# A change to a kernel

A Trainium2 kernel in raw Bass. Each change is traced through the code before it is run; then its result is given, and at the end why.

## The inputs

From the reference program:

~~~python
kernel_name = 'mk_decoder_postln_d1_seqx_r8_41d2c4'
~~~

The reference program's inputs, by name, type and shape:

~~~text
x: float32 [32, 64, 512]
ctx_4096: float32 [32, 64, 512]
L0_attn_Wq: float32 [512, 4096]
L0_attn_Wk: float32 [512, 1024]
L0_attn_Wv: float32 [512, 1024]
L0_attn_Wo: float32 [4096, 512]
L0_attn_bo: float32 [512]
L0_xattn_Wq: float32 [64, 64]
L0_xattn_bq: float32 [64]
L0_xattn_Wk: float32 [64, 64]
L0_xattn_bk: float32 [64]
L0_xattn_Wv: float32 [64, 64]
L0_xattn_bv: float32 [64]
L0_xattn_Wo: float32 [64, 64]
L0_xattn_bo: float32 [64]
L0_ffn_weight: float32 [512, 512]
L0_ffn_bias: float32 [512]
L0_ffn_gate_w: float32 [8, 512]
L0_ffn_in_channel_scale: float32 [8, 512]
L0_ffn_out_channel_scale: float32 [8, 512]
~~~

## The kernel

This version passes the check below. Parts that the changes do not touch are left out, as marked.

~~~python
from contextlib import ExitStack
import concourse.bass as bass
import numpy as np
from concourse import mybir
ALU = mybir.AluOpType
ACT = mybir.ActivationFunctionType
AX_X = mybir.AxisListType.X
F32 = mybir.dt.float32
F32R = mybir.dt.float32r
P = 128
BANK = 512
B, T, C = 32, 64, 512
TOKENS = B * T
G, REP, D = 8, 4, 128
KT = C // P
CHUNK = 512
CHUNKS = TOKENS // CHUNK
PAIRS = CHUNK // P
TILES = TOKENS // P
GCOLS = (REP + 2) * D
KQCOLS = (REP + 1) * D
VGROUPS = C // D
XH, LH = 8, 64
E = 8
PART = 32
PARTS = 3 * PART
EPS = 1e-5
ATTN_SCALE = float(D) ** -0.5
CROSS_SCALE = float(LH) ** -0.5
MASKED = -1e38
ROPE_TILES = REP + 1
V_PRODUCTS = TILES * (G // VGROUPS)
V_LATE = 4
COS, SIN, MASK, IDENT, CONSTS = 0, T, 2 * T, 3 * T, 3 * T + P
BANK_PROJ, BANK_SCORE, BANK_TURN, BANK_ACC = 0, 2, 4, 6
BANK_V, BANK_K, BANK_Q, BANK_XS, BANK_Y, BANK_CROSS = 0, 2, 0, 2, 4, 4
BANK_ROUTE, BANK_X2, BANK_SIGN, BANK_IN, BANK_LOGIT, BANK_OUT = 6, 4, 7, 6, 7, 6
HALF = KT * LH
IDLE = 12
BEFORE_SCALE_OUT = {14: 3, 15: 3}
BEFORE_SIGN_PRODUCT = {12: 2, 13: 3, 14: 2, 15: 4}
BEFORE_SCALE_IN = {15: 1}
def decoder_layer(nc, x, ctx, wqkv, wo, attn_bo, consts, x_wq, x_bq, x_wk, x_bk, x_wv, x_bv,
                  x_wo, x_bo, f_w, f_bias, f_gate, f_in, f_out, out):
    outer = ExitStack()
    with outer:
        def sem(name):
            return outer.enter_context(nc.semaphore(name))
        def sb(stack, name, shape, dt=F32):
            return stack.enter_context(nc.sbuf_tensor(name, shape, dt))
        ps = outer.enter_context(nc.psum_tensor("ps", [P, 8, BANK], F32))
# ... lines 52 to 71 left out
        w_low = sb(one, "w_low", [P, KT, KQCOLS], F32R)
        wo_high = sb(one, "wo_high", [P, REP, C], F32R)
        wo_low = sb(one, "wo_low", [P, REP, C], F32R)
        stage = sb(one, "stage", [P, KT, KQCOLS])
        q_rot = sb(one, "q_rot", [P, 2, 8, 2, T])
# ... lines 77 to 79 left out
        prob = sb(one, "prob", [P, 16, T])
        pt = sb(one, "pt", [P, PAIRS, 2, 2 * P], F32R)
        v_raw = sb(one, "v_raw", [P, 2, PAIRS, 2, D])
        v_spare = sb(one, "v_spare", [P, 2, VGROUPS * D])
        v_high = sb(one, "v_high", [P, PAIRS, 2, D], F32R)
        v_low = sb(one, "v_low", [P, PAIRS, 2, D], F32R)
        o_high = sb(one, "o_high", [P, 2, REP, P], F32R)
        o_low = sb(one, "o_low", [P, 2, REP, P], F32R)
        row_max = sb(one, "row_max", [P, 16])
        row_sum = sb(one, "row_sum", [P, 16])
        row_inv = sb(one, "row_inv", [P, 16])
        v_all = nc.dram_tensor("v_all", (G // VGROUPS, CHUNKS, T, PAIRS, 2, VGROUPS, D), F32, kind="Internal").ap()
# ... lines 92 to 94 left out
        v_out = (v_spare[:, 0, :], v_spare[:, 1, :], v_late[:, 0, :], v_late[:, 1, :])
        stage_wo = stage[:, :, :].rearrange("p a b -> p (a b)")[:, 0:REP * C].rearrange("p (a b) -> p a b", a=REP)
        one.close()
        two = outer
# ... lines 99 to 165 left out
        BATCH = PAIRS
# ... lines 167 to 188 left out
        ALL = G * CHUNKS
        SMALL, BLOCKS, BIASES = 16 * 9, 16 * 10, 16 * 7
        def over_groups(iteration, finish):
            for g in range(G):
                for c in range(CHUNKS):
                    iteration(g * CHUNKS + c, g, c, g == 0 and c == 0, g == G - 1)
            finish(ALL)
        def live(t):
            return 0 <= t < TILES
        def segment(head):
            return (head % 2) * KT + head // 2
        def pair(bank):
            return ps[:, bank:bank + 2, 0:HALF].rearrange("p b (k o) -> p b k o", k=KT)
        def v_tile(i):
            return i // TILES, i % TILES
        def bank_v(i):
            return (BANK_PROJ + i % 2) if i < V_PRODUCTS - V_LATE else BANK_ACC + i % 2
        T2 = T // 2
        LAYOUT = ((slice(0, T), slice(0, T)), (slice(T, T + T2), slice(T + T2, P)),
                  (slice(T + T2, P), slice(T, T + T2)))
        def score_columns(b, j):
            return (b // 2) * 4 + 2 * j + b % 2
        xt = x.rearrange("(i p) c -> p i c", p=P)
        def load_piece(eng, tiles, k, done):
            rows, at = LAYOUT[k]
            eng.dma_start(resid[rows, tiles, :], xt[at, tiles, :]).then_inc(done, 16)
        @block.sync
        def _(sp):
            def load_wv(q, groups):
                for i in groups:
                    sp.dma_start(stage[:, :, i * D:(i + 1) * D], wqkv[q * VGROUPS + i, :, :, KQCOLS:GCOLS])\
                        .then_inc(wv_loaded[i], 16)
# ... lines 221 to 225 left out
            for k in range(3):
                load_piece(sp, slice(2, PAIRS), k, x_rest_loaded)
            for c in range(1, CHUNKS):
                for rows, at in LAYOUT:
                    sp.dma_start(resid[rows, c * PAIRS:(c + 1) * PAIRS, :],
                                 xt[at, c * PAIRS:(c + 1) * PAIRS, :]).then_inc(x_loaded[c], 16)
            def load_v(n):
                if n >= 2:
# ... lines 234 to 244 left out
            def load_wo(g):
                sp.wait_ge(w_low_done, ROPE_TILES * (g + 1))
                sp.dma_start(stage_wo, wo[g]).then_inc(wo_loaded, 16)
            def load_wqkv(g):
                if g:
                    sp.wait_ge(wo_low_done, g)
                    sp.wait_ge(wo_low_rest_done, g)
                else:
                    sp.wait_ge(wv_low_done, 2 * VGROUPS)
                sp.dma_start(stage[:, :, :], wqkv[g, :, :, 0:KQCOLS]).then_inc(wqkv_loaded, 16)
# ... lines 255 to 298 left out
            def load_ctx(t):
                if t >= 2:
                    sp.wait_ge(k_projected, t - 1)
                    sp.wait_ge(v_projected, t - 1)
                sp.dma_start(ctx_t[:, t % 2, :], ct[t]).then_inc(ctx_loaded[t % 2], 16)
            def store(t):
                sp.wait_ge(x3_done, t + 1)
                for rows, at in LAYOUT:
                    sp.dma_start(ot[t][at, :], final[rows, t % 2, :]).then_inc(stored[t % 2], 16)
# ... lines 308 to 325 left out
        def _(pe):
            mm = nc.tensor.matmul
            pe.wait_ge(const_loaded, 16)
            def idle_turns(count):
                for _ in range(count):
                    nc.tensor.transpose(ps[:, BANK_PROJ, 0:P], ident, ident)
            def idle_products(count):
                for _ in range(count):
                    mm(ps[:, BANK_XS, :], sign_w[:, 0, 0:P], sign_w[:, 0, :], start=True, stop=True)
            def turn_x(t):
                if t < 2:
                    pe.wait_ge(x_tile_loaded[t], 16 * len(LAYOUT))
                elif t == 2:
                    pe.wait_ge(x_rest_loaded, 16 * len(LAYOUT))
                elif t % PAIRS == 0:
                    pe.wait_ge(x_loaded[t // PAIRS], 16 * len(LAYOUT))
                if t >= 6:
                    pe.wait_ge(x_low_done, t - 5)
# ... lines 344 to 365 left out
            def values(i):
                if i >= 2:
                    pe.wait_ge(v_copied, i - 1)
                values_part(i, slice(0, VGROUPS))
            def project(j, c):
                acc = ps[:, BANK_PROJ + j % 2, :]
                cols = slice(j * D, (j + 1) * D)
                tok = slice(c * CHUNK, (c + 1) * CHUNK)
                for k in range(KT):
                    mm(acc, w_high[:, k, cols], x_high[:, k, tok], start=(k == 0), stop=False)
                    mm(acc, w_high[:, k, cols], x_low[:, k, tok], start=False, stop=False)
                    last = mm(acc, w_low[:, k, cols], x_high[:, k, tok], start=False, stop=(k == KT - 1))
                last.then_inc(projected, 1)
            def turn_probs(m, h):
                pe.wait_ge(normed, 2 * m + h + 1)
                for q in range(2):
                    for j in range(2):
                        seg = (2 * h + q) * 4 + 2 * j
                        last = nc.tensor.transpose(
                            ps[:, BANK_TURN + h, (2 * q + j) * P:(2 * q + j + 1) * P],
                            prob[:, seg:seg + 2, :].rearrange("p a b -> p (a b)"), ident)
                last.then_inc(pt_turned, 1)
            def mix(m, r):
                bank = (BANK_ACC, BANK_ACC + 1, BANK_TURN, BANK_TURN + 1)[r]
                pe.wait_ge(pt_low_done, 2 * m + r // 2 + 1)
                pe.wait_ge(v_low_done, m + 1)
                for b in range(2):
                    acc = ps[:, bank, b * 2 * P:(b + 1) * 2 * P]
                    mm(acc, v_high[:, r, b, :], pt[:, r, b, :], start=True, stop=False)
                    last = mm(acc, v_low[:, r, b, :], pt[:, r, b, :], start=False, stop=True)
                last.then_inc(mixed, 1)
            def out_project(m, r):
                pe.wait_ge(o_low_done, 4 * m + r + 1)
                if r >= 2:
                    pe.wait_ge(resid_added, 4 * m + r - 1)
                acc = ps[:, BANK_ACC + r % 2, :]
                for h in range(REP):
                    mm(acc, o_high[:, r % 2, h, :], wo_high[:, h, :], start=(h == 0), stop=False)
                    mm(acc, o_high[:, r % 2, h, :], wo_low[:, h, :], start=False, stop=False)
                    last = mm(acc, o_low[:, r % 2, h, :], wo_high[:, h, :], start=False, stop=(h == REP - 1))
                last.then_inc(out_projected, 1)
            def score(n, first):
                if not first:
                    pe.wait_ge(masked, 2 * n)
                for j in range(2):
                    pe.wait_ge(rotated, ROPE_TILES * n + 2 * j + 3)
                    for h in range(2):
                        for r in range(2 * h, 2 * h + 2):
                            for late in (1, 0):
                                for half in range(2):
                                    for b in range(2):
                                        at = late if b == 0 else 1 - late
                                        keys = slice(0, T) if late or first else slice(at * T2, at * T2 + T2)
                                        out_rows = slice(half * T + at * T2, half * T + at * T2 + T2)
                                        col = (score_columns(2 * r + b, j) % 8) * T
                                        tok = (2 * r + b) * T
                                        last = mm(ps[out_rows, BANK_SCORE + h, col + keys.start:col + keys.stop],
                                                  q_rot[:, j, 2 * r + b, half, at * T2:at * T2 + T2],
                                                  k_rot[:, tok + keys.start:tok + keys.stop], start=True, stop=True)
                        if j == 1:
                            last.then_inc(scored, 1)
            def attention_a(m):
                if m >= 1:
                    pe.wait_ge(o_low_done, 4 * m)
                for h in range(2):
                    turn_probs(m, h)
            turn_x(0)
            idle_turns(IDLE)
            values_part(0, slice(0, 2))
            turn_x(1)
            values_part(1, slice(0, 2))
            values_part(0, slice(2, VGROUPS))
            turn_x(2)
            values_part(1, slice(2, VGROUPS))
            turn_x(3)
            for i in range(2, V_PRODUCTS - V_LATE):
                values(i)
                if i + 2 < TILES:
                    turn_x(i + 2)
            def iteration(n, g, c, first, last_group):
                m = n - 1
                for j in range(ROPE_TILES):
                    if j < 2 and first:
                        pe.wait_ge(v_copied, V_PRODUCTS - V_LATE - 1 + j)
                    if j == 0 and not first:
                        pe.wait_ge(cos_done, ROPE_TILES * n)
                    if j >= 2:
                        pe.wait_ge(cos_done, ROPE_TILES * n + j - 1)
                    if c == 0:
                        pe.wait_ge(w_low_done, ROPE_TILES * g + j + 1)
                    project(j, c)
                    if j == 1 and not first:
                        attention_a(m)
                    if j == REP - 1 and not first:
                        if n == 1:
                            pe.wait_ge(v_copied, V_PRODUCTS)
                        else:
                            pe.wait_ge(resid_added, 4 * m)
                        mix(m, 0)
                if first:
                    for i in range(V_PRODUCTS - V_LATE, V_PRODUCTS - 2):
                        values(i)
                else:
                    if c == 0:
                        pe.wait_ge(wo_low_done, g)
                        pe.wait_ge(wo_low_rest_done, g)
                    if c == 1:
                        pe.wait_ge(wo_low_done, g + 1)
                        pe.wait_ge(wo_low_rest_done, g + 1)
                    for r in range(1, PAIRS):
                        mix(m, r)
                    out_project(m, 0)
                score(n, first)
                if first:
                    for i in range(V_PRODUCTS - 2, V_PRODUCTS):
                        values(i)
                if not first:
                    for r in range(1, PAIRS):
                        out_project(m, r)
            def halves(b):
                return slice(b * T, (b + 1) * T)
            def project_v(t):
                pe.wait_ge(ctx_loaded[t % 2], 16 * (t // 2) + 16)
                if t == 0:
                    pe.wait_ge(blocks_loaded, BLOCKS)
                pe.wait_ge(q_copied, t + 1)
                for b in range(2):
                    for h in range(2):
                        last = mm(ps[halves(h), BANK_V + b, 0:HALF], blocks[halves(b), 2, 0:T],
                                  ctx_t[halves(b), t % 2, h * HALF:(h + 1) * HALF], start=True, stop=True)
                last.then_inc(v_projected, 1)
            def project_k(t):
                pe.wait_ge(ctx_loaded[t % 2], 16 * (t // 2) + 16)
                if t == 0:
                    pe.wait_ge(blocks_loaded, BLOCKS)
                if t == 0:
                    pe.wait_ge(masked, 2 * ALL)
                if 1 <= t <= 2:
                    pe.wait_ge(x_shifted, t)
                for k in range(KT):
                    for b in range(2):
                        for h in range(2):
                            last = mm(ps[halves(h), BANK_K + b, k * T:(k + 1) * T],
                                      ctx_t[halves(b), t % 2, k * P + h * LH:k * P + (h + 1) * LH],
                                      blocks[halves(b), 1, 0:T], start=True, stop=True)
                last.then_inc(k_projected, 1)
            def project_q(t):
                pe.wait_ge(x1_done, t + 1)
                if t == 0:
                    pe.wait_ge(blocks_loaded, BLOCKS)
                if t == 0:
                    pe.wait_ge(cos_done, ROPE_TILES * ALL)
                if t >= 1:
                    pe.wait_ge(xv_copied, t)
                for k in range(KT):
                    for b in range(2):
                        for h in range(2):
                            last = mm(ps[halves(h), BANK_Q + b, k * T:(k + 1) * T],
                                      resid[halves(b), t, k * P + h * LH:k * P + (h + 1) * LH],
                                      blocks[halves(b), 0, 0:T], start=True, stop=True)
                last.then_inc(q_projected, 1)
            def score_x(t):
                pe.wait_ge(k_copied, t + 1)
                pe.wait_ge(q_copied, t + 1)
                for k in range(KT):
                    for h in range(2):
                        for b in range(2):
                            last = mm(ps[halves(b), BANK_XS + h, k * LH:(k + 1) * LH],
                                      xq_turn[halves(h), b, k, :], xk_turn[halves(h), b, k, :],
                                      start=True, stop=True)
                last.then_inc(x_scored, 1)
            def weigh(t):
                pe.wait_ge(x_normed, t + 1)
                if t == 0:
                    pe.wait_ge(pt_low_done, 2 * ALL)
                if t >= 1:
                    pe.wait_ge(sum2_done, t)
                for k in range(KT):
                    for b in range(2):
                        for h in range(2):
                            last = mm(ps[halves(h), BANK_Y + b, k * T:(k + 1) * T],
                                      xnorm[halves(b), segment(h * KT + k), :], blocks[halves(b), 3, 0:T],
                                      start=True, stop=True)
                last.then_inc(weighed, 1)
            def cross(t):
                pe.wait_ge(y_copied, t + 1)
                pe.wait_ge(xv_copied, t + 1)
                if t == 1:
                    pe.wait_ge(o_low_done, 4 * ALL)
                if t >= 1:
                    pe.wait_ge(x2_copied, t)
                for k in range(KT):
                    for h in range(2):
                        for b in range(2):
                            last = mm(ps[halves(b), BANK_CROSS + h, k * LH:(k + 1) * LH],
                                      y[halves(h), b, k, :], xv[halves(h), t % 3, b, k * LH:(k + 1) * LH],
                                      start=True, stop=True)
                last.then_inc(crossed, 1)
            def turn_x2(t):
                pe.wait_ge(x2_done, t + 1)
                if t == 0:
                    pe.wait_ge(o_low_done, 4 * ALL - 1)
                for k in range(KT):
                    last = nc.tensor.transpose(ps[:, BANK_X2, k * P:(k + 1) * P],
                                               x2[:, t % 2, k * P:(k + 1) * P], ident)
                last.then_inc(x2_turned, 1)
            def logits(t):
                pe.wait_ge(x2_copied, t + 1)
                if t == 0:
                    pe.wait_ge(small_loaded, SMALL)
                for k in range(KT):
                    last = mm(ps[:, BANK_LOGIT, 0:E], x2_turn[:, t % 2, k, :], gate_w[:, k, :],
                              start=(k == 0), stop=(k == KT - 1))
                last.then_inc(logits_done, 1)
            def route(t):
                pe.wait_ge(routed, t + 1)
                if t == 0:
                    pe.wait_ge(resid_added, 4 * ALL - 1)
                if t >= 1:
                    pe.wait_ge(out_scale_copied, t)
                nc.tensor.transpose(ps[0:PARTS, BANK_ROUTE, 0:P], routing[:, :].bitcast(F32), ident)\
                    .then_inc(routing_turned, 1)
            def scale_in(t):
                pe.wait_ge(routing_copied, t + 1)
                if t == 0:
                    pe.wait_ge(scales_ready, 1)
                for k in range(KT):
                    last = mm(ps[:, BANK_IN, k * P:(k + 1) * P], scales[:, 0, k * P:(k + 1) * P],
                              routing_turn[:, :], start=True, stop=True)
                last.then_inc(in_scaled, 1)
            def scale_out(t):
                pe.wait_ge(routing_copied, t + 1)
                if t == 0:
                    pe.wait_ge(scales_ready, 1)
                pe.wait_ge(u_done, t + 1)
                mm(ps[:, BANK_OUT, :], routing_turn[:, :], scales[:, 1, :], start=True, stop=True)\
                    .then_inc(out_scale_ready, 1)
# ... lines 603 to 615 left out
            def finish(n):
# ... lines 617 to 624 left out
                pe.wait_ge(resid_added, 4 * ALL - 4)
                mix(ALL - 1, 0)
                project_q(1)
                project_k(1)
                pe.wait_ge(resid_added, 4 * ALL - 4)
                mix(ALL - 1, 1)
                project_v(1)
                score_x(1)
# ... lines 633 to 640 left out
                pe.wait_ge(y_copied, 2)
                mix(ALL - 1, 2)
                mix(ALL - 1, 3)
                out_project(ALL - 1, 0)
                out_project(ALL - 1, 1)
# ... lines 646 to 692 left out
        def _(act):
            def copy(dst, src):
                return nc.scalar.activation(dst, src, ACT.Copy)
            def split_x_high(t):
                act.wait_ge(x_turned, t + 1)
                copy(x_high[:, :, t * P:(t + 1) * P],
                     ps[:, 2 + t % 6, :].rearrange("p (k t) -> p k t", k=KT)).then_inc(x_high_done, 1)
            def copy_values(i):
                act.wait_ge(v_product, i + 1)
                if i >= 4:
                    act.wait_ge(v_stored[i % 4], 32 * (i // 4))
                copy(v_out[i % 4], ps[:, bank_v(i), :]).then_inc(v_copied, 1)
            def store_values(i):
                q, t = v_tile(i)
                act.wait_ge(v_copied, i + 1)
                for b in range(2):
                    act.dma_start(v_all[q, t // PAIRS, :, t % PAIRS, b, :, :].rearrange("t g d -> t (g d)"),
                                  v_out[i % 4][b * T:(b + 1) * T, :]).then_inc(v_stored[i % 4], 16)
            def swap(n, c, j):
                slot, bank = (c + j) % 2, BANK_PROJ + j % 2
                act.wait_ge(projected, ROPE_TILES * n + j + 1)
                if ROPE_TILES * n + j >= 2:
                    act.wait_ge(rotated, ROPE_TILES * n + j - 1)
                copy(swapped[0:64, slot, :], ps[64:128, bank, :])
                copy(swapped[64:128, slot, :], ps[0:64, bank, :]).then_inc(swap_done, 1)
            def exponential(m):
                for h in range(2):
                    act.wait_ge(shifted, 2 * m + h + 1)
                    half = prob[:, 8 * h:8 * h + 8, :]
                    nc.scalar.activation(half, half, ACT.Exp, scale=ATTN_SCALE).then_inc(exp_done, 1)
            def turn_high(m, h):
                act.wait_ge(pt_turned, 2 * m + h + 1)
                if m >= 1:
                    act.wait_ge(mixed, 4 * m)
                for b in range(2):
                    rows = slice(b * T, (b + 1) * T)
                    last = copy(pt[rows, 2 * h:2 * h + 2, b, :],
                                ps[rows, BANK_TURN + h, :].rearrange("p (q j) -> p q j", q=2))
                last.then_inc(pt_high_done, 1)
            def mixed_high(m, r):
                bank = (BANK_ACC, BANK_ACC + 1, BANK_TURN, BANK_TURN + 1)[r]
                act.wait_ge(mixed, 4 * m + r + 1)
                if r >= 2 or m >= 1:
                    act.wait_ge(out_projected, 4 * m + r - 1)
                src = ps[:, bank, :].rearrange("p (b h t) -> p b h t", b=2, h=REP)
                dst = o_high[:, r % 2, :, :].rearrange("p h (b t) -> p b h t", b=2)
                copy(dst, src).then_inc(o_high_done, 1)
            def apply_norm(k, dst, src, done):
                nc.scalar.activation(dst, src, ACT.Identity, bias=offset[:, k:k + 1], scale=rstd[:, k:k + 1])\
                    .then_inc(done, 1)
            def apply_first(t):
                act.wait_ge(offset_done[0], t // BATCH + 1)
                nc.scalar.activation(resid[:, t, :], resid[:, t, :], ACT.Identity, bias=offset_1[:, t:t + 1],
                                     scale=rstd_1[:, t:t + 1]).then_inc(x1_done, 1)
            def apply_second(t):
                if t >= 2:
                    act.wait_ge(x2_turned, t - 1)
                    act.wait_ge(x2_biased_done, t - 1)
                act.wait_ge(offset_done[1], t + 1)
                apply_norm(1, x2[:, t % 2, :], xsum2[:, :], x2_done)
            def copy_scales():
                act.wait_ge(small_loaded, SMALL)
                act.wait_ge(scales_zeroed, 1)
                copy(scales[:, :, :], scales_raw[:, :, :]).then_inc(scales_high, 1)
            def copy_v(t):
                act.wait_ge(v_projected, t + 1)
                if t == 0:
                    act.wait_ge(bias_loaded, BIASES)
                if t >= 3:
                    act.wait_ge(crossed, t - 2)
                nc.scalar.activation(xv[:, t % 3, :, :], ps[:, BANK_V:BANK_V + 2, 0:HALF], ACT.Identity,
                                     bias=bias_cols[:, 0:1]).then_inc(xv_copied, 1)
            def x_exponential(t):
                act.wait_ge(x_shifted, t + 1)
                nc.scalar.activation(xprob[:, :, :], xprob[:, :, :], ACT.Exp, scale=CROSS_SCALE)\
                    .then_inc(x_exp_done, 1)
            def copy_y(t):
                act.wait_ge(weighed, t + 1)
                if t >= 1:
                    act.wait_ge(crossed, t)
                copy(y[:, :, :, :], pair(BANK_Y)).then_inc(y_copied, 1)
            def copy_x2(t):
                act.wait_ge(x2_turned, t + 1)
                if t >= 2:
                    act.wait_ge(u_done, t - 1)
                copy(x2_turn[:, t % 2, :, :], ps[:, BANK_X2, :].rearrange("p (k t) -> p k t", k=KT))\
                    .then_inc(x2_copied, 1)
            def route_exponential(t):
                act.wait_ge(r_max_done, t + 1)
                if t >= 1:
                    act.wait_ge(routed, t)
                nc.scalar.activation(r_exp[:, :], ps[:, BANK_LOGIT, 0:E], ACT.Exp, bias=r_max[:, 0:1],
                                     accum_out=r_sum[:, 0:1]).then_inc(r_exp_done, 1)
            def copy_route(t):
                act.wait_ge(routing_turned, t + 1)
                if t >= 1:
                    act.wait_ge(out_scale_ready, t)
                copy(routing_turn[:, :], ps[0:PARTS, BANK_ROUTE, 0:P]).then_inc(routing_copied, 1)
            def copy_out_scale(t):
                act.wait_ge(out_scale_ready, t + 1)
                if t >= 1:
                    act.wait_ge(scaled_done, t)
                copy(out_scale[:, :], ps[:, BANK_OUT, :]).then_inc(out_scale_copied, 1)
            def split_u(t):
                act.wait_ge(u_done, t + 1)
                if t >= 1:
                    act.wait_ge(signed_done, t)
                copy(u_high[:, :, :], u[:, :, :]).then_inc(u_high_done, 1)
            def apply_last(t):
                if t >= 2:
                    act.wait_ge(stored[t % 2], 16 * len(LAYOUT) * (t // 2))
                act.wait_ge(offset_done[2], t + 1)
                apply_norm(2, final[:, t % 2, :], xsum3[:, t % 2, :], x3_done)
# ... lines 806 to 816 left out
            def iteration(n, g, c, first, last_group):
                m = n - 1
                last_chunk = last_group and c == CHUNKS - 1
                swap(n, c, 0)
                for j in range(1, ROPE_TILES):
                    swap(n, c, j)
                    if j == 1 and not first:
                        turn_high(m, 0)
                        turn_high(m, 1)
                    if j == REP - 1 and not first:
                        mixed_high(m, 0)
                    if j == REP and not first:
                        mixed_high(m, 1)
                    if last_chunk:
# ... lines 831 to 849 left out
                if last_chunk:
                    for t in range(PAIRS, 2 * PAIRS):
                        apply_first(t)
            def finish(n):
# ... lines 854 to 894 left out
        def _(dve):
            v = nc.vector
            def low(dst, src, high):
                return v.tensor_tensor(dst, src, high, ALU.subtract)
            def split_w_high(g, n, j):
                cols = slice(j * D, (j + 1) * D)
                dve.wait_ge(wqkv_loaded, 16 * g + 16)
                dve.wait_ge(projected, ROPE_TILES * n + j + 1)
                v.tensor_copy(w_high[:, :, cols], stage[:, :, cols]).then_inc(w_high_done, 1)
            def split_wv_high(q, i):
                dve.wait_ge(wv_loaded[i], 16 * (q + 1))
                cols = slice(i * D, (i + 1) * D)
                v.tensor_copy(wv_high[q][:, :, cols], stage[:, :, cols]).then_inc(wv_high_done, 1)
            def split_wo_high(g, n):
                dve.wait_ge(wo_loaded, 16 * g + 16)
                if n is not None:
                    dve.wait_ge(out_projected, 4 * n)
                else:
                    dve.wait_ge(v_product, V_PRODUCTS)
                v.tensor_copy(wo_high[:, :, :], stage_wo).then_inc(wo_high_done, 1)
                if g:
                    dve.wait_ge(wo_high_done, g + 1)
                    low(wo_low[:, 2:REP, :], stage_wo[:, 2:REP, :], wo_high[:, 2:REP, :].bitcast(F32))\
                        .then_inc(wo_low_rest_done, 1)
            def split_first_wo_low(k):
                heads = slice(2 * k, 2 * k + 2)
                dve.wait_ge(wo_high_done, 1)
                low(wo_low[:, heads, :], stage_wo[:, heads, :], wo_high[:, heads, :].bitcast(F32))\
                    .then_inc((wo_low_done, wo_low_rest_done)[k], 1)
            def split_x_low(t):
                dve.wait_ge(x_high_done, t + 1)
                low(x_low[:, :, t * P:(t + 1) * P],
                    ps[:, 2 + t % 6, :].rearrange("p (k t) -> p k t", k=KT),
                    x_high[:, :, t * P:(t + 1) * P].bitcast(F32)).then_inc(x_low_done, 1)
            def split_first_w_high(j):
                cols = slice(j * D, (j + 1) * D)
                v.tensor_copy(w_high[:, :, cols], stage[:, :, cols]).then_inc(w_high_done, 1)
# ... lines 932 to 958 left out
            def times_cos(n, c, j):
                slot, bank = (c + j) % 2, BANK_PROJ + j % 2
                if n == 0 and j == 0:
                    dve.wait_ge(tables_set, 1)
                dve.wait_ge(swap_done, ROPE_TILES * n + j + 1)
                if ROPE_TILES * n + j >= 2:
                    dve.wait_ge(rotated, ROPE_TILES * n + j - 1)
                v.tensor_tensor(by_cos[:, slot, :].rearrange("p (b t) -> p b t", t=2 * T),
                                ps[:, bank, :].rearrange("p (b t) -> p b t", t=2 * T),
                                cos.unsqueeze(1).to_broadcast([P, 4, 2 * T]), ALU.mult).then_inc(cos_done, 1)
            def mask(m):
                for h in range(2):
                    dve.wait_ge(scored, 2 * m + h + 1)
                    if m >= 1:
                        dve.wait_ge(pt_turned, 2 * m)
                    v.tensor_tensor(prob[:, 8 * h:8 * h + 8, :].rearrange("p (a b) s -> p a (b s)", b=2),
                                    ps[:, BANK_SCORE + h, :].rearrange("p (a s) -> p a s", s=2 * T),
                                    causal.unsqueeze(1).to_broadcast([P, 4, 2 * T]), ALU.add).then_inc(masked, 1)
            def maxima(m):
                for h in range(2):
                    seg = slice(8 * h, 8 * h + 8)
                    dve.wait_ge(masked, 2 * m + h + 1)
                    v.tensor_reduce(row_max[:, seg], prob[:, seg, :], AX_X, ALU.max).then_inc(max_done, 1)
            def subtract_maxima(m):
                for h in range(2):
                    seg = slice(8 * h, 8 * h + 8)
                    dve.wait_ge(max_done, 2 * m + h + 1)
                    v.tensor_tensor(prob[:, seg, :], prob[:, seg, :],
                                    row_max[:, seg].unsqueeze(2).to_broadcast([P, 8, T]),
                                    ALU.subtract).then_inc(shifted, 1)
            def sums(m):
                for h in range(2):
                    seg = slice(8 * h, 8 * h + 8)
                    dve.wait_ge(exp_done, 2 * m + h + 1)
                    v.tensor_reduce(row_sum[:, seg], prob[:, seg, :], AX_X, ALU.add).then_inc(sum_done, 1)
                for h in range(2):
                    seg = slice(8 * h, 8 * h + 8)
                    dve.wait_ge(sum_done, 2 * m + h + 1)
                    v.reciprocal(row_inv[:, seg], row_sum[:, seg]).then_inc(inv_done, 1)
            def normalise_probs(m):
                for h in range(2):
                    seg = slice(8 * h, 8 * h + 8)
                    dve.wait_ge(inv_done, 2 * m + h + 1)
                    v.tensor_tensor(prob[:, seg, :], prob[:, seg, :],
                                    row_inv[:, seg].unsqueeze(2).to_broadcast([P, 8, T]),
                                    ALU.mult).then_inc(normed, 1)
            def turn_low(m, h):
                dve.wait_ge(pt_high_done, 2 * m + h + 1)
                for b in range(2):
                    rows, others = slice(b * T, (b + 1) * T), slice((1 - b) * T, (2 - b) * T)
                    last = low(pt[others, 2 * h:2 * h + 2, b, :],
                               ps[rows, BANK_TURN + h, :].rearrange("p (q j) -> p q j", q=2),
                               pt[rows, 2 * h:2 * h + 2, b, :].bitcast(F32))
                last.then_inc(pt_low_done, 1)
            def mixed_low(m, r):
                bank = (BANK_ACC, BANK_ACC + 1, BANK_TURN, BANK_TURN + 1)[r]
                dve.wait_ge(o_high_done, 4 * m + r + 1)
                perm = "p h (b t) -> p b h t"
                low(o_low[:, r % 2, :, :].rearrange(perm, b=2),
                    ps[:, bank, :].rearrange("p (b h t) -> p b h t", b=2, h=REP),
                    o_high[:, r % 2, :, :].bitcast(F32).rearrange(perm, b=2)).then_inc(o_low_done, 1)
            def add(m, c, r):
                dve.wait_ge(out_projected, 4 * m + r + 1)
                if m < CHUNKS:
                    dve.wait_ge(biased, PAIRS * m + r + 1)
                tile = resid[:, c * PAIRS + r, :]
                v.tensor_tensor(tile, ps[:, BANK_ACC + r % 2, :], tile, ALU.add).then_inc(resid_added, 1)
            def first_stats(t):
                dve.wait_ge(resid_added, 4 * (ALL - CHUNKS) + t + 1)
                v.bn_stats(stats_1[:, t, :], resid[:, t, :]).then_inc(norm_step[0], 1)
            def first_moments(t):
                dve.wait_ge(norm_step[0], 2 * t + 1)
                v.bn_aggr(moments_1[:, t, :], stats_1[:, t, :]).then_inc(norm_step[0], 1)
            def first_norm(t):
                first_stats(t)
                first_moments(t)
            def second_stats(t):
                dve.wait_ge(sum2_done, t + 1)
                if t >= 1:
                    dve.wait_ge(norm_step[1], 2 * t)
                v.bn_stats(stats[:, 1, :], xsum2[:, :]).then_inc(norm_step[1], 1)
            def second_moments(t):
                dve.wait_ge(norm_step[1], 2 * t + 1)
                if t >= 1:
                    dve.wait_ge(offset_done[1], t)
                v.bn_aggr(moments[:, 1, :], stats[:, 1, :]).then_inc(norm_step[1], 1)
            def last_stats(t):
                dve.wait_ge(sum3_done, t + 1)
                if t >= 1:
                    dve.wait_ge(norm_step[2], 2 * t)
                v.bn_stats(stats[:, 2, :], xsum3[:, t % 2, :]).then_inc(norm_step[2], 1)
            def last_moments(t):
                dve.wait_ge(norm_step[2], 2 * t + 1)
                if t >= 1:
                    dve.wait_ge(offset_done[2], t)
                v.bn_aggr(moments[:, 2, :], stats[:, 2, :]).then_inc(norm_step[2], 1)
            def with_bias(dst, bank, k):
                return v.tensor_tensor(dst, pair(bank),
                                       bias_rows[:, k:k + 1, :].unsqueeze(1).to_broadcast([P, 2, KT, T]), ALU.add)
            def copy_k(t):
                dve.wait_ge(k_projected, t + 1)
                if t == 0:
                    dve.wait_ge(bias_loaded, BIASES)
                if t >= 1:
                    dve.wait_ge(x_scored, t)
                with_bias(xk_turn[:, :, :, :], BANK_K, 1).then_inc(k_copied, 1)
            def copy_q(t):
                dve.wait_ge(q_projected, t + 1)
                if t == 0:
                    dve.wait_ge(bias_loaded, BIASES)
                if t >= 1:
                    dve.wait_ge(x_scored, t)
                with_bias(xq_turn[:, :, :, :], BANK_Q, 0).then_inc(q_copied, 1)
            def x_max_of(t):
                dve.wait_ge(x_scored, t + 1)
                scores = ps[:, BANK_XS:BANK_XS + 2, 0:HALF].rearrange("p a (h e) -> p a h e", e=LH)
                v.tensor_reduce(x_max[:, :].rearrange("p (a h) -> p a h", a=2), scores, AX_X, ALU.max)\
                    .then_inc(x_max_done, 1)
            def x_shift(t):
                scores = ps[:, BANK_XS:BANK_XS + 2, 0:HALF].rearrange("p a (h e) -> p a h e", e=LH)
                dve.wait_ge(x_max_done, t + 1)
                if t >= 1:
                    dve.wait_ge(x_normed, t)
                v.tensor_tensor(xprob[:, :, :].rearrange("p (a h) e -> p a h e", a=2), scores,
                                x_max[:, :].rearrange("p (a h) -> p a h", a=2).unsqueeze(3)
                                .to_broadcast([P, 2, KT, LH]), ALU.subtract).then_inc(x_shifted, 1)
            def x_sum_of(t):
                dve.wait_ge(x_exp_done, t + 1)
                v.tensor_reduce(x_sum[:, :], xprob[:, :, :], AX_X, ALU.add).then_inc(x_sum_done, 1)
            def x_inverse(t):
                dve.wait_ge(x_sum_done, t + 1)
                v.reciprocal(x_inv[:, :], x_sum[:, :]).then_inc(x_inv_done, 1)
            def add_cross(t):
                dve.wait_ge(crossed, t + 1)
                if t >= 1:
                    dve.wait_ge(x2_done, t)
                v.scalar_tensor_tensor(xsum2[:, :].rearrange("p (h l) -> p h l", h=2),
                                       ps[:, BANK_CROSS:BANK_CROSS + 2, 0:HALF], bias_cols[:, 1:2],
                                       resid[:, t, :].rearrange("p (h l) -> p h l", h=2),
                                       ALU.add, ALU.add).then_inc(sum2_done, 1)
            def route_max(t):
                dve.wait_ge(logits_done, t + 1)
                v.tensor_reduce(r_max[:, :], ps[:, BANK_LOGIT, 0:E], AX_X, ALU.max, negate=True)\
                    .then_inc(r_max_done, 1)
            def route_inverse(t):
                dve.wait_ge(r_exp_done, t + 1)
                v.reciprocal(r_inv[:, :], r_sum[:, :]).then_inc(r_inv_done, 1)
            def route_high(t):
                dve.wait_ge(r_inv_done, t + 1)
                if t == 0:
                    dve.wait_ge(routing_zeroed, 1)
                if t >= 1:
                    dve.wait_ge(routing_turned, t)
                high = routing[:, 0:2 * PART].rearrange("p (a e) -> p a e", a=2)[:, :, 0:E]
                v.tensor_scalar(high, r_exp[:, :].unsqueeze(1).to_broadcast([P, 2, E]), r_inv[:, 0:1], None,
                                ALU.mult).then_inc(routed_high, 1)
            def route_low(t):
                dve.wait_ge(routed_high, t + 1)
                v.scalar_tensor_tensor(routing[:, 2 * PART:2 * PART + E], r_exp[:, :], r_inv[:, 0:1],
                                       routing[:, 0:E].bitcast(F32), ALU.mult, ALU.subtract).then_inc(routed, 1)
            def scale_u(t):
                dve.wait_ge(in_scaled, t + 1)
                if t >= 1:
                    dve.wait_ge(u_low_done, t)
                v.tensor_tensor(u[:, :, :], ps[:, BANK_IN, :].rearrange("p (k t) -> p k t", k=KT),
                                x2_turn[:, t % 2, :, :], ALU.mult).then_inc(u_done, 1)
            def scale_signed(t):
                dve.wait_ge(signed_done, t + 1)
                dve.wait_ge(out_scale_copied, t + 1)
                if t >= 2:
                    dve.wait_ge(x3_done, t - 1)
                v.tensor_tensor(xsum3[:, t % 2, :], ps[:, BANK_SIGN, :], out_scale[:, :], ALU.mult)\
                    .then_inc(scaled_done, 1)
            def values_low(n, first):
                dve.wait_ge(v_high_done, n + 1)
                low(v_low[:, :, :, :], v_raw[:, n % 2, :, :, :], v_high[:, :, :, :].bitcast(F32))\
                    .then_inc(v_low_done, 1)
            def iteration(n, g, c, first, last_group):
                m, mc = n - 1, (c - 1) % CHUNKS
                last_chunk = last_group and c == CHUNKS - 1
                last_of_group = c == CHUNKS - 1 and not last_group
                hoisted = last_group and c >= 2
                times_cos(n, c, 0)
                if last_of_group:
                    split_w_high(g + 1, n, 0)
                times_cos(n, c, 1)
                if hoisted:
                    first_norm(c * PAIRS - 2 * PAIRS)
                if last_of_group:
                    split_w_high(g + 1, n, 1)
                if not first:
                    turn_low(m, 0)
                    turn_low(m, 1)
                if n == 1:
                    split_first_wo_low(0)
                for j in range(2, ROPE_TILES):
                    times_cos(n, c, j)
                    if last_of_group:
                        split_w_high(g + 1, n, j)
                    if hoisted:
                        first_norm(c * PAIRS - 2 * PAIRS + j - 1)
                    if j == REP - 1 and not first:
                        mixed_low(m, 0)
                    if j == REP and not first:
                        mixed_low(m, 1)
                    if n == 1 and j == 2:
                        split_first_wo_low(1)
                if first:
                    values_low(n, first)
                    mask(n)
                    maxima(n)
                    subtract_maxima(n)
                    sums(n)
                    normalise_probs(n)
                    split_wo_high(0, None)
                else:
                    add(m, mc, 0)
                    mixed_low(m, 2)
                    mask(n)
                    maxima(n)
                    add(m, mc, 1)
                    mixed_low(m, 3)
                    subtract_maxima(n)
                    values_low(n, first)
                if not first:
                    sums(n)
                    normalise_probs(n)
                if not first:
                    if last_chunk:
                        dve.wait_ge(bias_loaded, BIASES)
                    add(m, mc, 2)
                    add(m, mc, 3)
                if c == 0 and not first:
                    split_wo_high(g, n)
            def finish(n):
                first_stats(8)
                copy_q(0)
                copy_k(0)
                turn_low(ALL - 1, 0)
                x_max_of(0)
                first_stats(9)
                x_shift(0)
                first_moments(8)
                copy_q(1)
                x_sum_of(0)
                x_inverse(0)
                copy_k(1)
                turn_low(ALL - 1, 1)
                x_max_of(1)
                first_stats(10)
                x_shift(1)
                first_moments(9)
                copy_q(2)
                x_sum_of(1)
                x_inverse(1)
                copy_k(2)
                add_cross(0)
                second_stats(0)
                second_moments(0)
                x_max_of(2)
                mixed_low(ALL - 1, 0)
                first_stats(11)
                mixed_low(ALL - 1, 1)
                x_shift(2)
                add(ALL - 1, CHUNKS - 1, 0)
                mixed_low(ALL - 1, 2)
                add(ALL - 1, CHUNKS - 1, 1)
                mixed_low(ALL - 1, 3)
                first_moments(10)
                copy_q(3)
                x_sum_of(2)
                x_inverse(2)
                copy_k(3)
                add_cross(1)
                second_stats(1)
                route_max(0)
                second_moments(1)
                x_max_of(3)
                route_inverse(0)
                first_stats(12)
                route_high(0)
                x_shift(3)
                first_moments(11)
                route_low(0)
                add(ALL - 1, CHUNKS - 1, 2)
                copy_q(4)
                x_sum_of(3)
                add(ALL - 1, CHUNKS - 1, 3)
                scale_u(0)
                x_inverse(3)
                copy_k(4)
                add_cross(2)
                second_stats(2)
                route_max(1)
                second_moments(2)
                x_max_of(4)
                route_inverse(1)
                first_stats(13)
                route_high(1)
                x_shift(4)
            over_groups(iteration, finish)
            for s in range(6, TILES + 6):
# ... lines 1261 to 1298 left out
        def _(pool):
            gp = nc.gpsimd
            def split_w_low(g, j):
                cols = slice(j * D, (j + 1) * D)
                pool.wait_ge(w_high_done, ROPE_TILES * g + j + 1)
                gp.tensor_tensor(w_low[:, :, cols], stage[:, :, cols], w_high[:, :, cols].bitcast(F32),
                                 ALU.subtract).then_inc(w_low_done, 1)
            def split_wo_low(g):
                pool.wait_ge(wo_high_done, g + 1)
                gp.tensor_tensor(wo_low[:, 0:2, :], stage_wo[:, 0:2, :], wo_high[:, 0:2, :].bitcast(F32),
                                 ALU.subtract).then_inc(wo_low_done, 1)
            def rotate(n, c, j, first):
# ... lines 1311 to 1313 left out
                pairs = swapped[:, slot, :].rearrange("p (b t) -> p b t", t=2 * T)
                if first and j == 0:
                    pool.wait_ge(tables_set, 1)
                gp.tensor_tensor(pairs, pairs, sin.unsqueeze(1).to_broadcast([P, 4, 2 * T]), ALU.mult)\
                    .then_inc(sin_done, 1)
                pool.wait_ge(sin_done, ROPE_TILES * n + j + 1)
                pool.wait_ge(cos_done, ROPE_TILES * n + j + 1)
                if j == 0 and not first:
                    pool.wait_ge(scored, 2 * n)
                dst = k_rot[:, :].rearrange("p (b t) -> p b t", t=T) if j == 0 else \
# ... lines 1324 to 1326 left out
            def add_bias(c):
                if c == 0:
                    pool.wait_ge(x_turned, TILES)
                    pool.wait_ge(bo_loaded, 16)
                for t in range(c * PAIRS, (c + 1) * PAIRS):
                    gp.tensor_tensor(resid[:, t, :], resid[:, t, :], bo_row, ALU.add).then_inc(biased, 1)
            for k, value in enumerate((EPS, -0.5, -1.0)):
# ... lines 1334 to 1359 left out
            def iteration(n, g, c, first, last_group):
# ... lines 1361 to 1363 left out
                if 1 <= n <= CHUNKS:
                    add_bias(n - 1)
                if c == CHUNKS - 1 and not last_group:
                    for j in range(ROPE_TILES):
                        if j == 3:
                            pool.wait_ge(shifted, 2 * (n + 1))
                        split_w_low(g + 1, j)
                if c == 0 and not first:
                    split_wo_low(g)
                if last_group and c >= 2:
                    power_first(c - 2)
            over_groups(iteration, lambda n: None)
# ... lines 1376 to 1391 left out
            def power_second(t):
                if t >= 1:
                    pool.wait_ge(x2_done, t)
                power(1, t)
            def power_last(t):
                if t >= 1:
                    pool.wait_ge(x3_done, t)
                power(2, t)
            def x_normalise(t):
                pool.wait_ge(x_inv_done, t + 1)
                if t >= 1:
                    pool.wait_ge(weighed, t)
                gp.tensor_tensor(xnorm[:, :, :], xprob[:, :, :],
                                 x_inv[:, :].unsqueeze(2).to_broadcast([P, XH, LH]), ALU.mult).then_inc(x_normed, 1)
            def bias_x2(t):
                pool.wait_ge(x2_done, t + 1)
                if t >= 3:
                    pool.wait_ge(sum3_done, t - 2)
                gp.tensor_tensor(x2_biased[:, t % 3, :], x2[:, t % 2, :], fbias_row[:, :], ALU.add)\
                    .then_inc(x2_biased_done, 1)
            def add_last(t):
                pool.wait_ge(scaled_done, t + 1)
                pool.wait_ge(x2_biased_done, t + 1)
                gp.tensor_tensor(xsum3[:, t % 2, :], xsum3[:, t % 2, :], x2_biased[:, t % 3, :], ALU.add)\
                    .then_inc(sum3_done, 1)
            def u_rest(t):
                pool.wait_ge(u_high_done, t + 1)
                if t >= 1:
                    pool.wait_ge(signed_done, t)
                gp.tensor_tensor(u_low[:, :, :], u[:, :, :], u_high[:, :, :].bitcast(F32),
                                 ALU.subtract).then_inc(u_low_done, 1)
            def split_scales():
                pool.wait_ge(scales_high, 1)
                rows = slice(PART, PART + E)
                gp.tensor_tensor(scales[rows, :, :], scales_raw[rows, :, :], scales[rows, :, :].bitcast(F32),
                                 ALU.subtract).then_inc(scales_ready, 1)
            def sign_tile(k):
                if k:
                    pool.wait_ge(sign_step, 3 * k)
                gp.tensor_scalar(below[:, :], raw_w[:, k, :], 0.0, None, ALU.is_lt).then_inc(sign_step, 1)
                gp.tensor_scalar(raw_w[:, k, :], raw_w[:, k, :], 0.0, None, ALU.is_gt).then_inc(sign_step, 1)
                pool.wait_ge(sign_step, 3 * k + 2)
                gp.tensor_tensor(sign_w[:, k, :], raw_w[:, k, :], below[:, :], ALU.subtract).then_inc(sign_step, 1)
# ... lines 1435 to 1441 left out
            for s in range(9, TILES + 13):
# ... lines 1443 to 1448 left out
                if live(s - 11):
                    bias_x2(s - 11)
                if 8 <= s - 4 < TILES and (s - 4) % 4 == 0:
                    power_first((s - 4) // 4)
                if live(s - 13):
# ... lines 1454 to 1460 left out
def _shape_constants():
    freqs = (1.0 / np.float32(10000.0) ** (np.arange(0, D, 2, dtype=np.float32) / D)).astype(np.float32)
    angle = np.arange(T, dtype=np.float32)[None, :] * freqs[:, None]
    cos, sin = np.cos(angle).astype(np.float32), np.sin(angle).astype(np.float32)
    table = np.zeros((P, CONSTS), np.float32)
    table[:, COS:COS + T] = np.concatenate([cos, cos])
    table[:, SIN:SIN + T] = np.concatenate([-sin, sin])
    late = np.arange(T)[None, :] > (np.arange(P) % T)[:, None]
    table[:, MASK:MASK + T] = np.where(late, np.float32(MASKED), np.float32(0))
    table[:, IDENT:IDENT + P] = np.eye(P, dtype=np.float32)
    return table
def _halves(w, heads):
    return w.reshape(C, heads, D // 2, 2).transpose(0, 1, 3, 2).reshape(C, heads, D)
def kernel(**inputs):
# ... lines 1475 to 1477 left out
    wk = _halves(a["L0_attn_Wk"], G).reshape(C, G, 1, D)
    wq = _halves(a["L0_attn_Wq"], G * REP).reshape(C, G, REP, D)
    wv = a["L0_attn_Wv"].reshape(C, G, 1, D)
    wqkv = np.concatenate([wk, wq, wv], axis=2).reshape(KT, P, G, GCOLS).transpose(2, 1, 0, 3)
    wo = a["L0_attn_Wo"].reshape(G, REP, D, C).transpose(0, 2, 1, 3)
    arrays = {
        "x": a["x"].reshape(TOKENS, C), "ctx": a["ctx_4096"].reshape(TOKENS, C),
# ... lines 1485 to 1493 left out
    args = [nc.dram_tensor(k, v.shape, mybir.dt.from_np(v.dtype), kind="ExternalInput").ap()
            for k, v in arrays.items()]
    args.append(nc.dram_tensor("out", (TOKENS, C), F32, kind="ExternalOutput").ap())
# ... lines 1497 to 1500 left out
~~~

## The check

Each version is built for the chip and then run in the instruction-level simulator with its race detector on. The run must end, and the outputs must be finite and agree with the reference within bounds. A version can fail by a data race, a semaphore race, a deadlock, NaN or inf, wrong values, a read of memory that it has not written, or a refusal by the build. The simulator fills memory that was never written with NaN and refuses most reads of bytes that still belong to an earlier tile. The race detector takes semaphore waits and drains, with what follows from them, as order. Queue order serves between TensorE's matmuls and transposes, except in the row-tile case below; on another engine it does not order a compute instruction's write after an earlier compute instruction's read, whatever the distance. It also counts as data races, when nothing orders them, two engines on one PSUM bank and 32-partition quadrant, reads included; two matmuls from different row tiles of one tiling mode into one bank and quadrant; and two Pool instructions in which different Q7 cores both read or both write the same 16 partitions, the cores being counted from each operand's start partition. A wait on an engine's compute instruction covers its earlier compute instructions. Most reads of SBUF or PSUM bytes last written under another tensor's name are refused, padding included.

## Change 1, to the kernel above

~~~diff
--- before.py
+++ after.py
@@ -466,14 +466,14 @@
                     for i in range(V_PRODUCTS - V_LATE, V_PRODUCTS - 2):
                         values(i)
                 else:
+                    for r in range(1, PAIRS):
+                        mix(m, r)
                     if c == 0:
                         pe.wait_ge(wo_low_done, g)
                         pe.wait_ge(wo_low_rest_done, g)
                     if c == 1:
                         pe.wait_ge(wo_low_done, g + 1)
                         pe.wait_ge(wo_low_rest_done, g + 1)
-                    for r in range(1, PAIRS):
-                        mix(m, r)
                     out_project(m, 0)
                 score(n, first)
                 if first:
@@ -1149,8 +1149,6 @@
                 if not first:
                     turn_low(m, 0)
                     turn_low(m, 1)
-                if n == 1:
-                    split_first_wo_low(0)
                 for j in range(2, ROPE_TILES):
                     times_cos(n, c, j)
                     if last_of_group:
@@ -1161,8 +1159,8 @@
                         mixed_low(m, 0)
                     if j == REP and not first:
                         mixed_low(m, 1)
-                    if n == 1 and j == 2:
-                        split_first_wo_low(1)
+                    if n == 1 and j >= REP - 1:
+                        split_first_wo_low(j - REP + 1)
                 if first:
                     values_low(n, first)
                     mask(n)
~~~

### Trace

1. Hunks, in order.
   - PE `iteration`, `else` branch: `mix(m, 1..3)` (banks 7, 4, 5; semaphore `mixed`) moves ahead of the `wo_low_done` / `wo_low_rest_done` waits. `out_project(m, 0)` stays behind them.
   - DVE `iteration`: `split_first_wo_low(0)` after the `turn_low` pair is removed.
   - DVE j loop: the call at `j == 2` becomes `j >= REP - 1`, with index `j - REP + 1`. It touches `stage_wo`, `wo_high`, `wo_low` and the two semaphores.

2. Index check. REP = 4 and ROPE_TILES = 5, so j = 3 gives k = 0 (heads 0:2, `wo_low_done`) and j = 4 gives k = 1 (heads 2:4, `wo_low_rest_done`). Each part is written once, only at n == 1. Each call keeps its own `dve.wait_ge(wo_high_done, 1)`, and that increment comes from `split_wo_high(0, None)` at the end of n = 0. Coverage of `wo_low` is complete.

3. Does any mix need the moved waits for its operands? `mix` reads `v_high`, `v_low` and `pt`, never `wo_*`. It waits `pt_low_done, 2*m + r//2 + 1` and `v_low_done, m + 1`. At m = 0, r = 1 needs pt_low 1 (pairs 0 and 1); r = 2, 3 need 2. `turn_low` waits `pt_high_done`, so the ACT halves of `pt` are covered too. `values_low` waits `v_high_done`. The operands stand on their own waits.

4. Could the old waits have protected a bank that the mixes overwrite? Bank 7 at n = 1 last held late value products. `pe.wait_ge(v_copied, V_PRODUCTS)` comes before `mix(0, 0)`, earlier on this queue. For n >= 2, `resid_added, 4 * m` covers all four adds of m-1, including r = 3 on bank 7. Banks 4 and 5 hold turned probabilities; r = 2, 3 wait pt_low 2m+2, so both `turn_low` reads are over, and those followed ACT's reads. No bank depended on the moved waits.

5. Deadlock at n = 1? DVE now reaches split 0 only after `mixed_low(0, 0)`, and split 1 only after `mixed_low(0, 1)`. The latter needs o_high_done 2, from ACT `mixed_high(0, 1)`, which waits mixed 2; with r = 1 and m = 0 its `out_projected` wait is skipped. mixed 2 comes from `mix(0, 1)`, which PE now issues before waiting for wo_low. With PE's old order this would be a cycle (PE on rest_done, DVE on mixed 2); the first hunk removes it. Mixes 2 and 3 need nothing from later DVE work. `times_cos(1, 1, 4)` needs project 4, which PE issues before the branch. Both splits complete and `out_project(0, 0)` proceeds.

6. Side consumer: SP `load_wqkv(1)` waits both semaphores at 1 before overwriting `stage`, which `stage_wo` aliases. Those increments still follow the reads of `stage_wo`, so the WAR stays closed. The load comes later, yet `split_w_high(1, 3, 0)` first needs it at n = 3. SP call order is in the left-out lines. Work of n = 1 up to split 1 needs only v_raw of n = 0; the single `v_high` cannot be refilled for n = 1 before mix(0, 3) has read it, so a v load queued behind load_wqkv(1) is not required by split 1.

7. Middle trip, n = 5 (g = 1, c = 1, m = 4): mixes raise mixed to 20, then PE waits wo_low_done 2. Pool's `split_wo_low(1)` waits wo_high_done 2, and DVE's `split_wo_high(1, 4)` waits out_projected 16, all from m <= 3. Nothing there waits for m = 4. At c == 0, n = 4, the waits are for 1 each, long met. Last trip, n = 31 (c = 3): neither wait applies, so the mix order is unchanged.

8. Output buffers: `mixed_high(m, 2)` overwrites o_high slot 0 only after out_projected 4m+1, and `mixed_low` follows o_high_done. Issuing mixes early cannot disturb slot 0 before `out_project(m, 0)` reads it.

9. Semaphore race? wo_low_done goes 0 to 1 by DVE, and Pool's first increment needs wo_high_done 2, from a later DVE instruction whose completion covers the earlier split. Waits for 1 can be met by DVE's increment alone; wo_low_rest_done has DVE as sole writer. No ambiguity.

10. Weighing: the riskiest place is DVE's split 1 behind `mixed_low(0, 1)`, closed by `mix(m, r)` now preceding `pe.wait_ge(wo_low_rest_done, g + 1)`. Early bank-7 writes are closed by `v_copied` and `resid_added`. Only the unseen SP order leaves residue. The forecast is a pass.

Verdict before the run: it passes the check (chance of passing: 93 in 100).

### Result

The version passed the check.

## Why change 1 passed

A near version deadlocked:

~~~text
DeadlockException: Deadlock detected!
simulate(): machine quiescent with 9 timeline(s) still parked — deadlock:
  Core 0: ACT waits for PE, PE waits for DVE, DVE waits for ACT.
  Core 0: ACT is stuck at I-10414 (Activation, kernel.py:695): mixed (Sem153) is 1 and must be >= 2. PE I-1138 (Matmult, kernel.py:395) would add 1, but comes 4 instructions after I-1134, where PE is stuck; 126 more instructions would add to it.
  Core 0: PE is stuck at I-1134 (EventSemaphore, just before kernel.py:394): wo_low_rest_done (Sem134) is 0 and must be >= 1. DVE I-12496 (TensorTensor, kernel.py:898) would add 1, but comes 1 instruction after I-12494, where DVE is stuck; 7 more instructions would add to it.
[cut]
~~~

From that version to this one:

~~~diff
--- before.py
+++ after.py
@@ -467,4 +467,6 @@
                         values(i)
                 else:
+                    for r in range(1, PAIRS):
+                        mix(m, r)
                     if c == 0:
                         pe.wait_ge(wo_low_done, g)
@@ -473,6 +475,4 @@
                         pe.wait_ge(wo_low_done, g + 1)
                         pe.wait_ge(wo_low_rest_done, g + 1)
-                    for r in range(1, PAIRS):
-                        mix(m, r)
                     out_project(m, 0)
                 score(n, first)
~~~

The place most likely to break is `n == 1`. The call giving `wo_low_rest_done` now follows `mixed_low(m, 1)` on DVE. That call waits for `o_high_done` 2, so for ACT's `mixed_high(0, 1)`, which waits for `mixed` 2. Only `mix(0, 1)` can supply it. The changed PE code issues `for r in range(1, PAIRS): mix(m, r)` before `pe.wait_ge(wo_low_rest_done, g + 1)`, so the chain ends.

The near version keeps the mixes behind that wait, and its message shows the cycle. ACT has `mixed` at 1 and needs 2. PE is stuck on `wo_low_rest_done` 0, with the needed Matmult behind it. DVE's TensorTensor that would increment it comes 1 instruction after where DVE is stuck. The only differing lines are the position of the mix loop.

The move is free for data. `mix` reads `pt`, `v_high` and `v_low`, under its own `pt_low_done` and `v_low_done` waits. Bank 7 is released by `v_copied` at `n == 1` and by `resid_added, 4 * m` later. Banks 4 and 5 are released by `pt_low_done`. `out_project(m, 0)`, the reader of `wo_low`, stays behind both waits. The deciding rule, that an engine's later instructions cannot pass its unmet wait, is seen in the code and the message.

The trace in hindsight. The forecast was right. Step 5 decided it: it walked DVE, ACT and PE at `n == 1` and named the cycle that the old PE order would give, which the near run then showed. Recounted: `mixed` reaches 20 for m = 4, `split_wo_high(1, 4)` waits for `out_projected` 16, and the last trip is n = 31. Step 6 rested on left-out SP lines for the order of loads. Its argument that no v load is needed by then was partly a guess. The pass settles that doubt for the simulator, as no deadlock arose. Chip behaviour was not run.

To carry over. When a producer is moved later on one engine, behind work that needs another engine's output, check that the other engine issues that output before it waits for the producer, at the first trip where the wait is unmet.
